# A change to a kernel

A Trainium2 kernel in raw Bass. Each change is traced through the code before it is run; then its result is given, and at the end why.

## The inputs

From the reference program:

~~~python
kernel_name = 'mk_gnn_ffn_d2_gnn_r32_2df3e9'
~~~

The reference program's inputs, by name, type and shape:

~~~text
x: float32 [3125, 256]
src: int32 [53125]
dst: int32 [53125]
edge_weight1: float32 [53125, 1]
L0_gnn_Wq: float32 [256, 256]
L0_gnn_Wk: float32 [256, 256]
L0_gnn_Wv: float32 [256, 256]
L0_gnn_Wp: float32 [256, 256]
L0_gnn_bp: float32 [256]
L0_gnn_ln1_g: float32 [256]
L0_gnn_ln1_b: float32 [256]
L0_gnn_ln2_g: float32 [256]
L0_gnn_ln2_b: float32 [256]
L0_gnn_W1: float32 [256, 1024]
L0_gnn_b1: float32 [1024]
L0_gnn_W2: float32 [1024, 256]
L0_gnn_b2: float32 [256]
L0_ffn_router_w: float32 [8, 256]
L0_ffn_w1: float32 [8, 256, 256]
L0_ffn_b1: float32 [8, 256]
L0_ffn_w2: float32 [8, 256, 256]
L0_ffn_b2: float32 [8, 256]
L1_gnn_W0: float32 [256, 256]
L1_gnn_b0: float32 [256]
L1_gnn_g0: float32 [256]
L1_gnn_beta0: float32 [256]
L1_gnn_W1: float32 [256, 256]
L1_gnn_b1: float32 [256]
L1_gnn_g1: float32 [256]
L1_gnn_beta1: float32 [256]
L1_ffn_Wr: float32 [256, 8]
L1_ffn_br: float32 [8]
L1_ffn_ln_g: float32 [8, 256]
L1_ffn_ln_b: float32 [8, 256]
L1_ffn_W1: float32 [8, 256, 1024]
L1_ffn_b1: float32 [8, 1024]
L1_ffn_W2: float32 [8, 1024, 256]
L1_ffn_b2: float32 [8, 256]
~~~

## The kernel

This version passes the check below. Parts that the changes do not touch are left out, as marked.

~~~python
import math
import numpy as np
import concourse.bass as bass
from concourse import mybir
from contextlib import ExitStack
F32 = mybir.dt.float32
F16 = mybir.dt.float16
I32 = mybir.dt.int32
U16 = mybir.dt.uint16
ALU = mybir.AluOpType
ACT = mybir.ActivationFunctionType
AX = mybir.AxisListType
ALL_MAX = bass.bass_isa.ReduceOp.max
P = 128
N = 3125
D = 256
KD = D // P
NT = -(-N // P)
# ... lines 19 to 24 left out
HEADS, HD = 8, 32
FFN = 1024
EPS = 1e-5
NEXP, TOPK = 8, 2
BT = 256
# ... lines 30 to 35 left out
GK = -(-(NT * -(-ET // GT) + 2 * GTURN) // P)
# ... lines 37 to 45 left out
HS = 2 * QS
CHUNK = 6
WITHIN = "a window's tiles lie within the edges"
C_IDENT = 0
C_IOTA = C_IDENT + P
C_TRI = C_IOTA + P
C_ONES = C_TRI + P
# ... lines 53 to 55 left out
C_RANK = C_TRASH + NT * TOPK
C_TILE1 = C_RANK + NT * NEXP
C_TILER = C_TILE1 + ETP
C_WCOL = C_TILER + ETP
# ... lines 60 to 88 left out
    def __init__(self, eng, sem):
        self.eng, self.sem, self.n = eng, sem, 0
# ... lines 91 to 94 left out
def over_tiles(eng, step, count=NT):
    step(0, 0, 0, True, False)
    step(1, 1, 0, True, False)
    with eng.Fori(1, (count - 1) // 2) as i:
        step(2 * i, 0, i, False, False)
        step(2 * i + 1, 1, i, False, False)
    step(count - 1, 0, (count - 1) // 2, False, True)
# ... lines 102 to 121 left out
def wait_if(eng, sem, value):
    if not isinstance(value, int) or value > 0:
        eng.wait_ge(sem, value)
# ... lines 125 to 134 left out
        def _(pool):
            for lo, hi in runs:
                pool.sem_clear(range(lo, hi))
SOFTWARE = (["amax_kv_in"] + [f"kv_in{r}" for r in range(GTURN)] +
            [f"scattered{layer}_{g}" for layer in range(2) for g in range(NGRP)] + [f"y_in{n}" for n in range(NT)])
def at(i, n=1):
    return bass.ds(i, n)
# ... lines 142 to 144 left out
    nc, ST = k["nc"], k["ST"]
# ... lines 146 to 149 left out
        step = s.enter_context(nc.semaphore("ln_step" + tag))
        var_ready = s.enter_context(nc.semaphore("ln_var_ready" + tag))
        std_ready = s.enter_context(nc.semaphore("ln_std_ready" + tag))
        block = s.enter_context(nc.Block())
# ... lines 154 to 166 left out
            link(dve.scalar_tensor_tensor(out=k["NMR"][:], in0=msum, scalar=-0.5, in1=k["RSTD"][:],
                                          op0=ALU.mult, op1=ALU.mult))
        @block.scalar
        def _(act):
            act.wait_ge(var_ready, 1)
            act.activation(std, var, ACT.Sqrt, bias=k["EPSC"][:, 0:1]).then_inc(std_ready, 1)
def load_and_group(k):
    nc, a, C, ST = k["nc"], k["a"], k["C"], k["ST"]
    TC = ETP // TCH
    ident, ones = C[:, C_IDENT:C_IDENT + P], C[:, C_ONES:C_ONES + P]
    with ExitStack() as s:
        def sb(name, shape, dt=F32):
            return s.enter_context(nc.sbuf_tensor(name, shape, dt))
        def sem(name):
            return s.enter_context(nc.semaphore(name))
# ... lines 182 to 201 left out
        pD = s.enter_context(nc.psum_tensor("p_dst", [TC, TCH, P], F32))
# ... lines 203 to 211 left out
        step = sem("group_step")
        block = s.enter_context(nc.Block())
# ... lines 214 to 229 left out
        def _(pool):
            pool.memset(k["EPSC"][:], EPS)
            pool.memset(k["ST"][:, NT, :], 0.0)
            pool.memset(k["R"][:], 0.0)
            pool.memset(k["X"][:, NT, :], 0.0)
# ... lines 235 to 344 left out
def adjacency(k):
    nc, a, C = k["nc"], k["a"], k["C"]
    ENG = mybir.EngineType
    TURN = 4
    with ExitStack() as s:
        def sb(name, shape, dt=F32):
            return s.enter_context(nc.sbuf_tensor("adj_" + name, shape, dt))
        def sem(name):
            return s.enter_context(nc.semaphore("adj_" + name))
# ... lines 354 to 360 left out
        count_in, step, summed = sem("count_in"), sem("step"), sem("summed")
# ... lines 362 to 371 left out
        block = s.enter_context(nc.Block())
# ... lines 373 to 393 left out
        def _(dve):
# ... lines 395 to 416 left out
            wide = [P, CHUNK, P]
# ... lines 418 to 491 left out
def normalise(eng, k, out, rows, n):
    return eng.tensor_scalar(out, rows, column(k["RSTD"], n), column(k["NMR"], n), ALU.mult, ALU.add)
def heads(ap):
    return ap.rearrange("p (h c) -> p h c", c=HD + 1)
def qkv(k):
    nc, a, C, X, QX = k["nc"], k["a"], k["C"], k["X"], k["QX"]
    finish_ln(k, "0")
    ident = C[:, C_IDENT:C_IDENT + P]
    with ExitStack() as s:
        def sb(name, shape, dt=F32):
            return s.enter_context(nc.sbuf_tensor(name, shape, dt))
        def sem(name):
            return s.enter_context(nc.semaphore(name))
# ... lines 505 to 512 left out
        pT = [s.enter_context(nc.psum_tensor(f"p_hT{b}", [P, KD, P], F32)) for b in range(2)]
        pQ = [s.enter_context(nc.psum_tensor(f"p_q{b}", [P, 2 * D], F32)) for b in range(2)]
        pKV = [s.enter_context(nc.psum_tensor(f"p_kv{b}", [P, 2 * D], F32)) for b in range(2)]
        w_in, h_ready, turned, hT_ready = sem("w_in"), sem("h_ready"), sem("turned"), sem("hT_ready")
        mm_done, q_copied, squared, kv_ready = sem("mm_done"), sem("q_copied"), sem("squared"), sem("kv_ready")
# ... lines 518 to 520 left out
        block = s.enter_context(nc.Block())
        kv_rows = a["kv"].rearrange("(t p) d -> t p d", p=P)
        @block.sync
        def _(sp):
            sp.dma_start(w[:], a["w_qkv"]).then_inc(w_in, 16)
            def step(n, b, i, first, last):
                sp.wait_ge(kv_ready, n + 1)
                sp.dma_start(kv_rows[at(n)], kv[b][:]).then_inc(kv_stored[b], 16)
            over_tiles(sp, step)
            sp.wait_ge(kv_stored[0], 16 * ((NT + 1) // 2))
            sp.wait_ge(kv_stored[1], 16 * (NT // 2))
# ... lines 532 to 578 left out
        def _(pool):
            pool.memset(k["ACC"][:], 0.0)
            wide = [P, NT + 1, P]
            pool.tensor_tensor(k["WHERE"][:], C[:, C_IOTA:C_IOTA + P].unsqueeze(1).to_broadcast(wide),
                               C[:, C_WBASE:C_WBASE + NT + 1].unsqueeze(2).to_broadcast(wide), ALU.add)
            pool.wait_ge(most_ready, 1)
            pool.partition_all_reduce(mostall[:], most[:], P, ALL_MAX).then_inc(all_ready, 1)
# ... lines 586 to 608 left out
        def _(pe):
            def turn(n, b):
                pe.wait_ge(h_ready, n + 1)
                wait_if(pe, hT_ready, n - 1)
                for c in range(KD):
                    mm = pe.transpose(pT[b][:, c, :], hs[b][:, c * P:(c + 1) * P], ident)
                mm.then_inc(turned, 1)
# ... lines 616 to 635 left out
def attention_edges(k):
    nc, a, C, QX, ACC = k["nc"], k["a"], k["C"], k["QX"], k["ACC"]
    ident, where = C[:, C_IDENT:C_IDENT + P], k["WHERE"]
    ENG = mybir.EngineType
    RING = GTURN
    with ExitStack() as s:
        def sb(name, shape, dt=F32):
            return s.enter_context(nc.sbuf_tensor(name, shape, dt))
        def sem(name):
            return s.enter_context(nc.semaphore(name))
# ... lines 646 to 656 left out
        pT = [s.enter_context(nc.psum_tensor(f"p_turned{q}", [P, 4, P], F32)) for q in range(2)]
# ... lines 658 to 660 left out
        oh_ready, turned, oht_ready, q_ready = sem("oh_ready"), sem("oh_turned"), sem("oht_ready"), sem("q_ready")
# ... lines 662 to 664 left out
        block = s.enter_context(nc.Block())
# ... lines 666 to 674 left out
        def _(sp):
            def step(u, r, i, first):
                t, _ = group_of(nc, ENG.SP, k["GROUPS"], u)
                if not first:
                    sp.wait_ge(kv_in[r], 16 * GT * i)
                    sp.sem_inc(tally, 1)
                sp.dma_start(idx[r][:], a["src"][:, at(t, GT)]).then_inc(idx_in[r], 16)
            n = over_pairs_of_tiles(sp, step)
        @block.gpsimd
        def _(pool):
            def step(u, r, i, first):
                wait_if(pool, wv_ready, u + 1 - RING)
                pool.wait_ge(idx_in[r], 16 * (i + 1))
                pool.sem_inc(tally, 1)
                for j in range(GT):
                    pool.indirect_dma_start(kv[r][:, j, :], None, a["kv"], bass.IndirectOffsetOnAxis(
                        ap=idx[r][:, j:j + 1], axis=0)).then_inc(kv_in[r], 16)
            over_pairs_of_tiles(pool, step)
# ... lines 693 to 764 left out
        def _(pe):
            def turn(u, r, q):
                pe.wait_ge(oh_ready, u + 1)
                wait_if(pe, oht_ready, u - 1)
                for j in range(GT):
                    mm = pe.transpose(pT[q][:, j, :], oh[r][:, j, :], ident)
                mm.then_inc(turned, 1)
# ... lines 772 to 785 left out
            def step(u, r, i, first):
                q = r % 2
                spread_q(u + 2, q)
                turn(u + 3, (r + 3) % RING, 1 - q)
                if not (first and r < 2):
                    sum_up(u - 2, (r - 2) % RING, q, u - 1)
# ... lines 792 to 800 left out
def attention_max(k):
    nc, a, C, QX = k["nc"], k["a"], k["C"], k["QX"]
    ident, iota = C[:, C_IDENT:C_IDENT + P], C[:, C_IOTA:C_IOTA + P]
    FAR = 1e30
    with ExitStack() as s:
        def sb(name, shape, dt=F32):
            return s.enter_context(nc.sbuf_tensor("amax_" + name, shape, dt))
        def sem(name):
            return s.enter_context(nc.semaphore("amax_" + name))
# ... lines 810 to 812 left out
        cand, best = sb("candidates", [P, HEADS, P]), sb("best", [P, HEADS])
        most = sb("most", [P, NT + 1, HEADS])
        pT = s.enter_context(nc.psum_tensor("amax_p_turned", [P, 4 * P], F32))
# ... lines 816 to 818 left out
        oh_ready, turned, oht_ready, q_ready = sem("oh_ready"), sem("turned"), sem("oht_ready"), sem("q_ready")
        cand_ready, cand_turned, tile_done, step = (sem("cand_ready"), sem("cand_turned"), sem("tile_done"),
                                                    sem("step"))
        block = s.enter_context(nc.Block())
# ... lines 823 to 841 left out
        def _(dve):
            STEPS = 7
            def tile(v, g, j):
# ... lines 845 to 860 left out
                wide = [P, HEADS, P]
                dve.tensor_tensor(cand[:], pen[:].unsqueeze(1).to_broadcast(wide),
                                  score[:].unsqueeze(2).to_broadcast(wide), ALU.add).then_inc(cand_ready, 1)
# ... lines 864 to 877 left out
        def _(pe):
            def tile(v, g, j):
                _, w = group_of(nc, mybir.EngineType.PE, k["GROUPS"], g)
                pe.wait_ge(oh_ready, v + 1)
                pe.transpose(pT[:, 0:P], oh[:], ident).then_inc(turned, 1)
# ... lines 883 to 889 left out
def attention_out(k):
    nc, a, C, X, ACC, R, ST = k["nc"], k["a"], k["C"], k["X"], k["ACC"], k["R"], k["ST"]
    ident = C[:, C_IDENT:C_IDENT + P]
    with ExitStack() as s:
        def sb(name, shape, dt=F32):
            return s.enter_context(nc.sbuf_tensor(name, shape, dt))
        def sem(name):
            return s.enter_context(nc.semaphore(name))
# ... lines 898 to 901 left out
        part = [sb(f"proj_part{b}", [P, D]) for b in range(2)]
        pT = [s.enter_context(nc.psum_tensor(f"p_attn_turned{b}", [P, 4, P], F32)) for b in range(2)]
        pO = [s.enter_context(nc.psum_tensor(f"p_proj{b}", [P, 4 * P], F32)) for b in range(2)]
        w_in, step_done, o_ready, turned = sem("proj_w_in"), sem("rec_step"), sem("attn_ready"), sem("attn_turned")
        oT_ready, mm_done, part_ready, r_ready = (sem("attn_t_ready"), sem("proj_done"), sem("part_ready"),
                                                  sem("r_ready"))
        block = s.enter_context(nc.Block())
        @block.sync
        def _(sp):
            sp.dma_start(w[:], a["w_p"]).then_inc(w_in, 16)
            sp.dma_start(bp[:], a["rows0"][:, 0, :]).then_inc(w_in, 16)
        @block.vector
        def _(dve):
# ... lines 915 to 917 left out
            def divide(n, b):
                wait_if(dve, turned, n - 1)
# ... lines 920 to 923 left out
            def step(n, b, i, first, last):
                if not last:
                    divide(n + 2, b)
                dve.wait_ge(mm_done, n + 1)
                dve.scalar_tensor_tensor(out=part[b][:].unsqueeze(1), in0=X[:, at(n), :], scalar=column(k["RSTD"], n),
                                         in1=pO[b][:, 0:D].unsqueeze(1), op0=ALU.mult,
                                         op1=ALU.add).then_inc(part_ready, 1)
                dve.wait_ge(part_ready, n + 1)
                dve.scalar_tensor_tensor(out=R[:, at(n), :], in0=part[b][:].unsqueeze(1), scalar=column(k["NMR"], n),
                                         in1=bp[:].unsqueeze(1), op0=ALU.add, op1=ALU.add).then_inc(r_ready, 1)
# ... lines 934 to 937 left out
            dve.wait_ge(w_in, 32)
            over_tiles(dve, step)
        @block.scalar
        def _(act):
            def step(n, b, i, first, last):
                act.wait_ge(turned, n + 1)
                wait_if(act, mm_done, n - 1)
                act.copy(oT[b][:], pT[b][:, 0:KD, :]).then_inc(oT_ready, 1)
            over_tiles(act, step)
        @block.tensor
        def _(pe):
            def turn(n, b):
                pe.wait_ge(o_ready, n + 1)
                wait_if(pe, oT_ready, n - 1)
                for c in range(KD):
                    mm = pe.transpose(pT[b][:, c, :], o[b][:, c * P:(c + 1) * P], ident)
                mm.then_inc(turned, 1)
            def step(n, b, i, first, last):
                if not last:
                    turn(n + 1, 1 - b)
                pe.wait_ge(oT_ready, n + 1)
                wait_if(pe, part_ready, n - 1)
                for c in range(KD):
                    mm = pe.matmul(pO[b][:, 0:D], oT[b][:, c, :], w[:, c, :], start=(c == 0), stop=(c == KD - 1))
                mm.then_inc(mm_done, 1)
            turn(0, 0)
            pe.wait_ge(w_in, 32)
            over_tiles(pe, step)
def ffn_blocks(k):
    nc, a, C, R, ST = k["nc"], k["a"], k["C"], k["R"], k["ST"]
    ident = C[:, C_IDENT:C_IDENT + P]
    hidden = FFN
    HC, BR = hidden // P, BT // P
# ... lines 971 to 976 left out
    with ExitStack() as s:
        def sb(what, shape, dt=F32):
            return s.enter_context(nc.sbuf_tensor("ffn" + what, shape, dt))
        def sem(what):
            return s.enter_context(nc.semaphore("ffn" + what))
        pack = sb("_weights", [P, SIZE])
        rows = [sb(f"_rows{b}", [P, BR, D]) for b in range(2)]
        tT = [sb(f"_turned{b}", [P, KD, BT]) for b in range(2)]
        hid = [sb(f"_hidden{b}", [P, HC, BT]) for b in range(2)]
        y = [sb(f"_y{b}", [P, BR, D]) for b in range(2)]
        gb = sb("_affine_rows", [P, 2, D])
        pT = s.enter_context(nc.psum_tensor("ffn_p_turned", [P, KD, BT], F32))
        pH = [s.enter_context(nc.psum_tensor(f"ffn_p_hidden{c}", [P, 4 * P], F32)) for c in range(NH)]
        pY = [[s.enter_context(nc.psum_tensor(f"ffn_p_y{b}{r}", [P, 4 * P], F32)) for r in range(BR)]
              for b in range(2)]
        pack_in, gb_in = sem("_pack_in"), sem("_gb_in")
        rows_ready, turned, tT_ready = sem("_rows_ready"), sem("_turned_done"), sem("_tt_ready")
        hidden_done, gelu_done, y_done = sem("_hidden_done"), sem("_gelu_done"), sem("_y_done")
        y_ready, fin, norm, scaled = sem("_y_ready"), sem("_finish"), sem("_norm"), sem("_scaled")
        block = s.enter_context(nc.Block())
        @block.sync
        def _(sp):
            sp.dma_start(gb[:], a["rows0"][:, 1:3, :]).then_inc(gb_in, 16)
            sp.dma_start(pack[:], a["ffn"][0]).then_inc(pack_in, 16)
        @block.vector
        def _(dve):
            def prepare(j, b):
# ... lines 1004 to 1008 left out
                wide = [P, BR, D]
# ... lines 1010 to 1014 left out
            def copy_turned(j, b):
                dve.wait_ge(turned, j + 1)
                wait_if(dve, hidden_done, HC * (j - 1))
                dve.tensor_copy(tT[b][:], pT[:]).then_inc(tT_ready, 1)
# ... lines 1019 to 1038 left out
        def _(act):
            def step(j, b, i, first, last):
                if not first:
                    act.wait_ge(y_done, j - 1)
                for h in range(HC):
                    act.wait_ge(hidden_done, HC * j + h + 1)
                    act.activation(hid[b][:, h, :], pH[h % NH][:, 0:BT], ACT.Gelu,
                                   bias=pack[:, B1 + h:B1 + h + 1]).then_inc(gelu_done, 1)
            act.activation(y[0][:, 0, 0:1], k["EPSC"][:], ACT.Gelu)
            over_tiles(act, step, BLOCKS)
        @block.tensor
        def _(pe):
            def turn(j, b):
                pe.wait_ge(rows_ready, j + 1)
                wait_if(pe, tT_ready, j)
                for r in range(BR):
                    for c in range(KD):
                        mm = pe.transpose(pT[:, c, r * P:(r + 1) * P], rows[b][:, r, c * P:(c + 1) * P], ident)
                mm.then_inc(turned, 1)
            def step(j, b, i, first, last):
                pe.wait_ge(tT_ready, j + 1)
                for h in range(HC):
                    c = h % NH
                    wait_if(pe, gelu_done, HC * j + h + 1 - (NH if h >= NH else 0) - (0 if h >= NH else h + 1))
                    for d in range(KD):
                        lo = W1 + d * hidden + h * P
                        mm = pe.matmul(pH[c][:, 0:BT], pack[:, lo:lo + P], tT[b][:, d, :], start=(d == 0),
                                       stop=(d == KD - 1))
                    mm.then_inc(hidden_done, 1)
                if not last:
                    turn(j + 1, 1 - b)
                wait_if(pe, y_ready, j - 1)
                for h in range(HC):
                    pe.wait_ge(gelu_done, HC * j + h + 1)
                    for r in range(BR):
                        mm = pe.matmul(pY[b][r][:, 0:D], hid[b][:, h, r * P:(r + 1) * P],
                                       pack[:, W2 + h * D:W2 + (h + 1) * D], start=(h == 0), stop=(h == HC - 1))
                mm.then_inc(y_done, 1)
# ... lines 1077 to 1082 stand in the diff
    ffn_blocks(k)
    finish_ln(k, "2")
    with ExitStack() as s:
        gb = s.enter_context(nc.sbuf_tensor("ln2_rows", [P, 2, D], F32))
# ... lines 1087 to 1099 stand in the diff
                for n in range(part.start, part.stop):
# ... lines 1101 to 1111 stand in the diff
            link = Chain(dve, step_done)
# ... lines 1113 to 1119 stand in the diff
                for n in range(part.start, part.stop):
# ... lines 1121 to 1128 stand in the diff
        def sb(name, shape, dt=F32):
# ... lines 1130 to 1138 stand in the diff
        member, cum, slot = sb("member", bytok), k["RUN"], sb("slot", byexp)
        before = sb("before", bytok)
        ends, adj, binc, cnt = k["ENDS"], k["ADJ"], k["BINC"], sb("cnt", [P, NEXP])
# ... lines 1142 to 1182 stand in the diff
                link(dve.tensor_tensor(k["RSTD2"][:], k["NMR2"][:], k["VAR"][:], ALU.mult))
            link(dve.tensor_reduce(top[:], lg[:], AX.X, ALU.max))
            dve.tensor_tensor(lg[:], lg[:], wide(top[:]), ALU.subtract).then_inc(diff_ready, 1)
            dve.wait_ge(exp_ready, 1)
            link(dve.tensor_reduce(wsum[:], prob[:], AX.X, ALU.add))
            link(dve.reciprocal(wsum[:], wsum[:]))
            link(dve.tensor_tensor(prob[:], prob[:], wide(wsum[:]), ALU.mult))
            ranks = C[:, C_RANK:C_RANK + NT * NEXP].rearrange("p (t e) -> p t e", e=NEXP)
            for m, hit in ((m1, hit1), (m2, hit2)):
                link(dve.tensor_reduce(m[:], prob[:], AX.X, ALU.max))
                link(dve.tensor_tensor(cand[:], prob[:], wide(m[:]), ALU.is_equal))
                link(dve.tensor_tensor(cand[:], cand[:], ranks, ALU.mult))
                link(dve.tensor_reduce(rank[:], cand[:], AX.X, ALU.max))
                link(dve.tensor_tensor(hit[:], ranks, wide(rank[:]), ALU.is_equal))
# ... lines 1197 to 1218 left out
            link(dve.scalar_tensor_tensor(out=adj[:], in0=adj[:], scalar=float(BT), in1=ends[:, 0:NEXP], op0=ALU.mult,
# ... lines 1220 to 1224 left out
            link(dve.tensor_tensor(slot[:], before[:].rearrange("p e t -> p t e"),
                                   adj[:].unsqueeze(1).to_broadcast(byexp), ALU.add))
            for j, hit in ((0, hit1), (1, hit2)):
                link(dve.tensor_tensor(hit[:], hit[:], slot[:], ALU.mult))
                link(dve.tensor_reduce(where[:, :, j], hit[:], AX.X, ALU.add))
            link(dve.tensor_tensor(k["SLOT"][:], where[:],
                                   C[:, C_TRASH:C_TRASH + NT * TOPK].rearrange("p (t j) -> p t j", j=TOPK), ALU.add))
            link(dve.tensor_copy(pairs[:], binc[0:1, NEXP - 1:NEXP]))
# ... lines 1233 to 1265 stand in the diff
            pe.matmul(pTot[:, 0:NEXP * NT], ones, members, start=True, stop=True).then_inc(sums_ready, 1)
def second_ln(k):
    nc = k["nc"]
    with ExitStack() as s:
        std = s.enter_context(nc.sbuf_tensor("std2", [P, NT + 1], F32))
        std_ready, step = s.enter_context(nc.semaphore("std2_ready")), s.enter_context(nc.semaphore("ln2_step"))
        block = s.enter_context(nc.Block())
        @block.scalar
        def _(act):
            act.activation(std[:], k["RSTD2"][:], ACT.Sqrt, bias=k["EPSC"][:, 0:1]).then_inc(std_ready, 1)
        @block.vector
        def _(dve):
            link = Chain(dve, step)
            dve.wait_ge(std_ready, 1)
            link(dve.reciprocal(std[:], std[:]))
            link(dve.tensor_tensor(k["RSTD2"][:], k["RSTD"][:], std[:], ALU.mult))
            link(dve.tensor_tensor(k["NMR2"][:], k["NMR"][:], std[:], ALU.mult))
class Order:
    def __init__(self, k, stack, tag, p_keys, p_rows):
        nc = k["nc"]
        self.k, self.p_keys, self.p_rows = k, p_keys, p_rows
        def sb(name, shape, dt=F32):
            return stack.enter_context(nc.sbuf_tensor(tag + name, shape, dt))
# ... lines 1289 to 1294 left out
        self.first, self.by = sb("first_tile", [1, NB]), sb("needed_by", [1, NGRP, NB])
        self.need, self.need_i = sb("need", [1, NGRP]), sb("need_i", [1, NGRP], I32)
        self.step, self.diag_ready, self.keys_ready, self.hit_ready, self.rows_done, self.ready = (
            stack.enter_context(nc.semaphore(tag + what)) for what in
            ("step", "diag_ready", "keys_ready", "hit_ready", "rows_done", "ready"))
    def vector(self, dve):
        k, C = self.k, self.k["C"]
        link = Chain(dve, self.step)
        pid, ident = C[:, C_WCOL:C_WCOL + 1], C[:, C_IDENT:C_IDENT + P]
# ... lines 1304 to 1307 left out
        link(dve.scalar_tensor_tensor(out=self.cut[:, 1, :], in0=self.cut[:, 0, :], scalar=-float(BT), in1=ends,
                                      op0=ALU.add, op1=ALU.min))
# ... lines 1310 to 1317 left out
        link(dve.scalar_tensor_tensor(out=self.tiles[:], in0=self.expert[:, 0:1].to_broadcast([P, 2]), scalar=-float(NT),
                                      in1=self.count[:], op0=ALU.mult, op1=ALU.add))
        link(dve.tensor_scalar(self.tiles[:], self.tiles[:], 0.0, float(NT - 1), ALU.max, ALU.min))
        link(dve.tensor_scalar(self.key[:], self.tiles[:, 0:1], float(P), pid, ALU.mult, ALU.add))
        link(dve.scalar_tensor_tensor(out=self.key[:], in0=self.past[:], scalar=float(64 * P), in1=self.key[:],
                                      op0=ALU.mult, op1=ALU.add))
        dve.tensor_scalar(self.diag[:], ident, self.key[:, 0:1], None, ALU.mult).then_inc(self.diag_ready, 1)
        link(dve.scalar_tensor_tensor(out=self.tiles[:, 1:2], in0=self.past[:], scalar=float(P), in1=self.tiles[:, 1:2],
                                      op0=ALU.mult, op1=ALU.add))
# ... lines 1327 to 1330 left out
        link(dve.scalar_tensor_tensor(out=self.word[:], in0=self.expert[:], scalar=64.0, in1=pid, op0=ALU.mult,
                                      op1=ALU.add))
# ... lines 1333 to 1348 left out
    def tensor(self, pe):
        ones = self.k["C"][:, C_ONES:C_ONES + P]
        pe.wait_ge(self.diag_ready, 1)
        pe.matmul(self.p_keys[:, 0:NB], ones, self.diag[:, 0:NB], start=True, stop=True).then_inc(self.keys_ready, 1)
        pe.wait_ge(self.hit_ready, 1)
        pe.matmul(self.p_rows[0:1, 0:NB], self.word[:, 0:1], self.hit[:], start=True, stop=True)
        pe.matmul(self.p_rows[0:1, NB:2 * NB], self.tiles[:, 1:2], self.hit[:], start=True, stop=True)
        pe.matmul(self.p_rows[0:1, 2 * NB:3 * NB], self.group[:, 0:1], self.hit[:], start=True,
                  stop=True).then_inc(self.rows_done, 1)
# ... lines 1358 to 1362 left out
def experts(k, layer):
    nc, a, C, X, ST = k["nc"], k["a"], k["C"], k["X"], k["ST"]
    ident = C[:, C_IDENT:C_IDENT + P]
    hidden, affine, name, tag = (D, FFN)[layer], layer == 1, f"experts{layer}", f"experts{layer}_"
    HC, BR = hidden // P, BT // P
# ... lines 1368 to 1372 left out
    RING = 8
    with ExitStack() as s:
        def sb(what, shape, dt=F32):
            return s.enter_context(nc.sbuf_tensor(tag + what, shape, dt))
        def sem(what):
            return s.enter_context(nc.semaphore(tag + what))
# ... lines 1379 to 1382 left out
        tT = [sb(f"turned{b}", [P, KD, BT]) for b in range(2)]
# ... lines 1384 to 1388 left out
        pT = s.enter_context(nc.psum_tensor(tag + "p_turned", [P, KD, BT], F32))
        pH = [s.enter_context(nc.psum_tensor(f"{tag}p_hidden{c}", [P, 4 * P], F32)) for c in range(NH)]
        pY = [[s.enter_context(nc.psum_tensor(f"{tag}p_y{b}{r}", [P, 4 * P], F32)) for r in range(BR)]
              for b in range(2)]
        rows_in = [sem(f"rows_in{b}") for b in range(2)]
        turned, tT_ready = sem("turned_done"), sem("tt_ready")
# ... lines 1395 to 1397 left out
        slots_ready, first_done, x_ready, stored = sem("slots_ready"), sem("first_done"), sem("x_ready"), sem("stored")
# ... lines 1399 to 1404 left out
        block = s.enter_context(nc.Block())
# ... lines 1406 to 1412 left out
        def _(sp):
            def load_rows(j, b, used):
                slot, e = block_of(nc, mybir.EngineType.SP, k, j)
                group = sp.value_load(k["WHEN"][0:1, at(j)], min_val=1, max_val=NGRP)
                wait_if(sp, turned, used)
# ... lines 1418 to 1430 left out
            def step(j, b, i, first, last):
                e = load_rows(j, b, j - 1)
                if not first:
                    sp.wait_ge(y_done, j - 1)
                    sp.sem_inc(tally, 1)
                    sp.dma_start(pack[b][:, 0:G], a[name][at(e), :, 0:G].squeeze(0)).then_inc(pack_in[b], 16)
                    store(j - 2, b, j - 1)
                load_rest(e, b)
# ... lines 1439 to 1451 left out
            if layer:
                whole = N // P
                for lo in range(0, whole, 6):
                    hi = min(lo + 6, whole)
                    sp.wait_ge(x_ready, hi)
                    sp.dma_start(a["out"][lo * P:hi * P, :].rearrange("(t p) d -> p t d", p=P),
                                 X[:, lo:hi, :]).then_inc(stored, 16)
                sp.wait_ge(x_ready, NT)
# ... lines 1460 to 1540 left out
        def _(act):
            def step(j, b, i, first, last):
                if not first:
                    act.wait_ge(y_done, j - 1)
                for h in range(HC):
                    act.wait_ge(hidden_done, HC * j + h + 1)
                    act.activation(hid[b][:, h, :], pH[h % NH][:, 0:BT], ACT.Gelu,
                                   bias=pack[b][:, B1 + h:B1 + h + 1]).then_inc(gelu_done, 1)
            act.activation(warm[:], k["EPSC"][:], ACT.Gelu)
            over_blocks(act, step)
        @block.tensor
        def _(pe):
            def turn(j, b):
                pe.wait_ge(rows_in[b], 16 * (half[0] + 1))
                wait_if(pe, tT_ready, j)
                for r in range(BR):
                    for c in range(KD):
                        mm = pe.transpose(pT[:, c, r * P:(r + 1) * P], rows[b][:, r, c * P:(c + 1) * P], ident)
                mm.then_inc(turned, 1)
            def step(j, b, i, first, last):
# ... lines 1561 to 1563 left out
                for h in range(HC):
                    c = h % NH
                    wait_if(pe, gelu_done, HC * j + h + 1 - (NH if h >= NH else 0) - (0 if h >= NH else h + 1))
                    for d in range(KD):
                        lo = W1 + d * hidden + h * P
# ... lines 1569 to 1599 left out
def gnn_layer(k, layer):
    nc, a, C, X, R, ST = k["nc"], k["a"], k["C"], k["X"], k["R"], k["ST"]
    ident, ones = C[:, C_IDENT:C_IDENT + P], C[:, C_ONES:C_ONES + P]
    tag = f"gnn{layer}_"
    HALVES = ((HS // P, NT - HS // P), (0, HS // P))
    RING = 4
    with ExitStack() as outer:
        brows = outer.enter_context(nc.sbuf_tensor(tag + "brows", [P, 3, D], F32))
        with ExitStack() as s:
            def sb(name, shape, dt=F32):
                return s.enter_context(nc.sbuf_tensor(tag + name, shape, dt))
            def sem(name):
                return s.enter_context(nc.semaphore(tag + name))
# ... lines 1613 to 1616 left out
            wide = [sb(f"counts_wide{b}", [P, HS]) for b in range(2)]
            total = [sb(f"column_sums{h}", [P, HS]) for h in range(2)] if layer == 0 else None
            pB = [s.enter_context(nc.psum_tensor(f"{tag}p{b}", [P, 4 * P], F32)) for b in range(8)]
            w_in, raw_in = sem("w_in"), [sem(f"counts_in{r}") for r in range(RING)]
            wide_ready, wide_used, summed = sem("counts_ready"), sem("counts_used"), sem("summed")
            z_ready, turned, zT_ready = sem("z_ready"), sem("turned"), sem("zt_ready")
# ... lines 1623 to 1631 left out
            pT, pY, pD = pB[6], pB[7], pB[7]
# ... lines 1633 to 1638 left out
            def _(sp):
                sp.dma_start(w[:], a[f"w_g{layer}"]).then_inc(w_in, 16)
                sp.dma_start(brows[:], a[f"rows_g{layer}"]).then_inc(w_in, 16)
# ... lines 1642 to 1652 left out
            def _(act):
# ... lines 1654 to 1657 left out
                def widen(g, r, b, turn):
                    act.wait_ge(raw_in[r], turn)
# ... lines 1660 to 1662 left out
                    act.copy(wide[b][:], raw[r][:].rearrange("p q s -> p (q s)")).then_inc(wide_ready, 1)
                def copy_turned(n, b):
                    act.wait_ge(turned, n + 1)
                    wait_if(act, y_done, n - 1)
                    act.copy(zT[b][:], pT[:, 0:D].rearrange("p (c t) -> p c t", c=KD)).then_inc(zT_ready, 1)
# ... lines 1668 to 1687 left out
            def _(dve):
                link = Chain(dve, step)
                def make_z(n, b):
                    wait_if(dve, turned, n - 1)
                    if layer == 0:
                        normalise(dve, k, z[b][:].unsqueeze(1), X[:, at(n), :], n).then_inc(z_ready, 1)
                    else:
                        dve.tensor_copy(z[b][:].unsqueeze(1), R[:, at(n), :]).then_inc(z_ready, 1)
                def take_y(n):
                    dve.wait_ge(y_done, n + 1)
                    dve.tensor_copy(y[:, at(n), :], pY[:, 0:D].unsqueeze(1)).then_inc(y_ready, 1)
                def add_up(g, h, b):
                    if layer == 0:
                        dve.wait_ge(wide_ready, g + 1 + RING)
                        dve.wait_ge(summed, g + 2)
                        dve.tensor_tensor(total[h][:], total[h][:], wide[b][:], ALU.add).then_inc(summed, 1)
                def take_half(h):
                    lo, count = HALVES[h]
# ... lines 1706 to 1746 left out
            def _(pool):
# ... lines 1748 to 1750 left out
                pool.wait_ge(w_in, 32)
                with pool.Fori(0, NT) as n:
                    pool.wait_ge(y_ready, n + 1)
                    pool.wait_ge(z_ready, n + 1)
                    pool.tensor_tensor(R[:, at(n), :], y[:, at(n), :], brows[:, 0:1, :], ALU.add).then_inc(biased, 1)
            @block.tensor
            def _(pe):
                def turn(n, b):
                    pe.wait_ge(z_ready, n + 1)
                    wait_if(pe, zT_ready, n)
                    for c in range(KD):
                        mm = pe.transpose(pT[:, c * P:(c + 1) * P], z[b][:, c * P:(c + 1) * P], ident)
                    mm.then_inc(turned, 1)
                def times_w(n, b):
                    pe.wait_ge(zT_ready, n + 1)
                    wait_if(pe, y_ready, n)
                    for c in range(KD):
                        mm = pe.matmul(pY[:, 0:D], zT[b][:, c, :], w[:, c, :], start=(c == 0), stop=(c == KD - 1))
                    mm.then_inc(y_done, 1)
# ... lines 1770 to 1796 left out
                pe.wait_ge(w_in, 32)
                times_w(0, 0)
# ... lines 1799 to 1802 left out
                        step_of(2 * i + 2, h, 0, False, False)
                    step_of(NT - 2, h, 1, False, False)
                    step_of(NT - 1, h, 0, False, True)
                    degrees(h)
        finish_ln(k, f"_gnn{layer}")
        with ExitStack() as s:
            def sem(name):
# ... lines 1810 to 1818 stand in the diff
                    dve.wait_ge(normed, c + 1)
                    dve.tensor_tensor(R[:, part, :], R[:, part, :], brows[:, 1:2, :].to_broadcast([P, CH, D]),
                                      ALU.mult).then_inc(scaled, 1)
                    dve.wait_ge(scaled, c + 1)
                    dve.tensor_tensor(R[:, part, :], R[:, part, :], brows[:, 2:3, :].to_broadcast([P, CH, D]),
                                      ALU.add).then_inc(shifted, 1)
                if layer == 1:
                    for c, part in chunks_:
                        dve.wait_ge(silu_done, c + 1)
                        dve.tensor_tensor(X[:, part, :], X[:, part, :], R[:, part, :], ALU.add).then_inc(x_ready, 1)
                        dve.wait_ge(x_ready, c + 1)
                        for n in range(part.start, part.stop):
                            dve.bn_stats(ST[:, n, :], X[:, n, :])
            @block.scalar
            def _(act):
                def normed_chunk(part):
                    for n in range(part.start, part.stop):
                        ins = act.activation(R[:, n, :], R[:, n, :], ACT.Identity, bias=k["NMR"][:, n:n + 1],
                                             scale=k["RSTD"][:, n:n + 1])
                    ins.then_inc(normed, 1)
                normed_chunk(chunks_[0][1])
                for c, part in chunks_:
                    if c + 1 < len(chunks_):
# ... lines 1842 to 1847 stand in the diff
def chunks(w):
    r, c = w.shape
    return np.ascontiguousarray(w.reshape(r // P, P, c).transpose(1, 0, 2))
def spread(row):
    return np.ascontiguousarray(np.broadcast_to(row.reshape(1, -1), (P, row.size)))
def cols(row):
    return np.ascontiguousarray(row.reshape(-1, P).T)
def expert_packs(w1, b1, g, b, w2, b2):
    out = []
    for e in range(len(w1)):
        out.append(np.concatenate([chunks(w1[e]).reshape(P, -1), chunks(w2[e]).reshape(P, -1), cols(b1[e]),
                                   cols(g[e]), cols(b[e]), spread(b2[e])], axis=1))
    return np.stack(out)
def layout(inputs):
# ... lines 1862 to 1867 left out
    return {
# ... lines 1869 to 1883 left out
        "rows_g1": np.stack([spread(i["L1_gnn_" + n]) for n in ("b1", "g1", "beta1")], 1),
    }
def program(nc, a):
    with ExitStack() as life:
        k = {"nc": nc, "a": a}
        def keep(name, shape, dt=F32, until=life):
            k[name] = until.enter_context(nc.sbuf_tensor(name + "_kept", shape, dt))
        for name in SOFTWARE:
            k[name] = life.enter_context(nc.semaphore(name))
        keep("X", [P, NT + 1, D])
        keep("C", [P, C_END])
        keep("ST", [P, NT + 1, 6])
        keep("VAR", [P, NT + 1])
# ... lines 1897 to 1902 stand in the diff
            with ExitStack() as att:
                keep("DST", [P, ETP], F32, att)
                keep("SRC", [P, ETP], I32, att)
                keep("BIAS", [P, ETP], F32, att)
                keep("FLAG", [P, 1], F32, att)
                keep("MAXRUNS", [1, 2], I32, att)
                keep("GROUPS", [1, NG], I32, att)
                keep("GTURNS", [1, 1], I32, att)
                keep("WTAB", [1, 3 * (NW + 2)], I32, att)
                load_and_group(k)
                adjacency(k)
                keep("ACC", [P, NT + 1, VW], F32, att)
                keep("QX", [P, NT + 1, QW], F32, att)
# ... lines 1916 to 1941 left out
~~~

## The check

Each version is built for the chip and then run in the instruction-level simulator with its race detector on. The run must end, and the outputs must be finite and agree with the reference within bounds. A version can fail by a data race, a semaphore race, a deadlock, NaN or inf, wrong values, a read of memory that it has not written, or a refusal by the build. The simulator fills memory that was never written with NaN and refuses most reads of bytes that still belong to an earlier tile. The race detector takes semaphore waits and drains, with what follows from them, as order. Queue order serves between TensorE's matmuls and transposes, except in the row-tile case below; on another engine it does not order a compute instruction's write after an earlier compute instruction's read, whatever the distance. It also counts as data races, when nothing orders them, two engines on one PSUM bank and 32-partition quadrant, reads included; two matmuls from different row tiles of one tiling mode into one bank and quadrant; and two Pool instructions in which different Q7 cores both read or both write the same 16 partitions, the cores being counted from each operand's start partition. A wait on an engine's compute instruction covers its earlier compute instructions. Most reads of SBUF or PSUM bytes last written under another tensor's name are refused, padding included.

## Change 1, to the kernel above

~~~diff
--- before.py
+++ after.py
@@ -1077,6 +1077,55 @@
             turn(0, 0)
             pe.wait_ge(pack_in, 16)
             over_tiles(pe, step, BLOCKS)
+class Logits:
+    def __init__(self, k, stack, layer, chunks_):
+        nc = k["nc"]
+        self.k, self.layer, self.chunks = k, layer, chunks_
+        tag = f"logits{layer}_"
+        def sem(name):
+            return stack.enter_context(nc.semaphore(tag + name))
+        self.router = stack.enter_context(nc.sbuf_tensor(tag + "w", [P, KD, NEXP], F32))
+        self.tT = [stack.enter_context(nc.sbuf_tensor(f"{tag}turned{b}", [P, KD, P], F32)) for b in range(2)]
+        self.pT = [stack.enter_context(nc.psum_tensor(f"{tag}p_turned{b}", [P, 4, P], F32)) for b in range(2)]
+        self.pL = stack.enter_context(nc.psum_tensor(tag + "p_raw", [P, 4 * P], F32))
+        self.w_in, self.turned, self.tT_ready, self.times_w, self.done = (
+            sem("w_in"), sem("turned"), sem("tt_ready"), sem("times_w"), sem("done"))
+    def sync(self, sp):
+        sp.dma_start(self.router[:], self.k["a"][f"router{self.layer}"]).then_inc(self.w_in, 16)
+    def tensor(self, pe, x_ready):
+        X, C = self.k["X"], self.k["C"]
+        ident, ones = C[:, C_IDENT:C_IDENT + P], C[:, C_ONES:C_ONES + P]
+        def turn(n):
+            for c, part in self.chunks:
+                if n == part.start:
+                    pe.wait_ge(x_ready, c + 1)
+            wait_if(pe, self.tT_ready, n - 1)
+            for c in range(KD):
+                mm = pe.transpose(self.pT[n % 2][:, c, :], X[:, n, c * P:(c + 1) * P], ident)
+            mm.then_inc(self.turned, 1)
+        def times_w(n):
+            pe.wait_ge(self.tT_ready, n + 1)
+            for c in range(KD):
+                mm = pe.matmul(self.pL[:, NEXP * n:NEXP * (n + 1)], self.tT[n % 2][:, c, :], self.router[:, c, :],
+                               start=(c == 0), stop=(c == KD - 1))
+            mm.then_inc(self.times_w, 1)
+        pe.wait_ge(self.w_in, 16)
+        for c in range(KD):
+            mm = pe.matmul(self.pL[:, NEXP * NT:NEXP * (NT + 1)], ones, self.router[:, c, :], start=(c == 0),
+                           stop=(c == KD - 1))
+        turn(0)
+        for n in range(NT):
+            if n + 1 < NT:
+                turn(n + 1)
+            times_w(n)
+    def scalar(self, act, part):
+        for n in range(part.start, part.stop):
+            act.wait_ge(self.turned, n + 1)
+            wait_if(act, self.times_w, n - 1)
+            act.copy(self.tT[n % 2][:], self.pT[n % 2][:, 0:KD, :]).then_inc(self.tT_ready, 1)
+    def finish(self, act):
+        act.wait_ge(self.times_w, NT)
+        act.copy(self.k["RAW"][:].rearrange("p t e -> p (t e)"), self.pL[:, 0:NEXP * (NT + 1)])
 def ffn(k):
     nc, a, X, R, ST = k["nc"], k["a"], k["X"], k["R"], k["ST"]
     finish_ln(k, "1")
@@ -1087,13 +1136,18 @@
         gb_in, normed = s.enter_context(nc.semaphore("ln2_rows_in")), s.enter_context(nc.semaphore("normed"))
         step_done, x_ready = s.enter_context(nc.semaphore("ffn_step")), s.enter_context(nc.semaphore("ffn_x_ready"))
         b_added = s.enter_context(nc.semaphore("ln2_b_added"))
+        chunks_ = [(c, slice(lo, hi)) for c, (lo, hi) in enumerate(((0, 6), (6, 12), (12, 17), (17, 22), (22, NT)))]
+        logits = Logits(k, s, 0, chunks_)
         block = s.enter_context(nc.Block())
-        CH = 5
-        chunks_ = [(c, slice(CH * c, CH * c + CH)) for c in range(NT // CH)]
-        wide = [P, CH, D]
+        def wide(part):
+            return [P, part.stop - part.start, D]
         @block.sync
         def _(sp):
             sp.dma_start(gb[:], a["rows0"][:, 3:5, :]).then_inc(gb_in, 16)
+            logits.sync(sp)
+        @block.tensor
+        def _(pe):
+            logits.tensor(pe, x_ready)
         @block.scalar
         def _(act):
             for c, part in chunks_:
@@ -1101,11 +1155,15 @@
                     ins = act.activation(R[:, n, :], R[:, n, :], ACT.Identity, bias=k["NMR"][:, n:n + 1],
                                          scale=k["RSTD"][:, n:n + 1])
                 ins.then_inc(normed, 1)
+                if c:
+                    logits.scalar(act, chunks_[c - 1][1])
+            logits.scalar(act, chunks_[-1][1])
+            logits.finish(act)
         @block.gpsimd
         def _(pool):
             pool.wait_ge(gb_in, 16)
             for c, part in chunks_:
-                pool.tensor_tensor(X[:, part, :], X[:, part, :], gb[:, 1:2, :].to_broadcast(wide),
+                pool.tensor_tensor(X[:, part, :], X[:, part, :], gb[:, 1:2, :].to_broadcast(wide(part)),
                                    ALU.add).then_inc(b_added, 1)
         @block.vector
         def _(dve):
@@ -1113,7 +1171,7 @@
             dve.wait_ge(gb_in, 16)
             for c, part in chunks_:
                 dve.wait_ge(normed, c + 1)
-                link(dve.tensor_tensor(R[:, part, :], R[:, part, :], gb[:, 0:1, :].to_broadcast(wide), ALU.mult))
+                link(dve.tensor_tensor(R[:, part, :], R[:, part, :], gb[:, 0:1, :].to_broadcast(wide(part)), ALU.mult))
                 dve.wait_ge(b_added, c + 1)
                 dve.tensor_tensor(X[:, part, :], X[:, part, :], R[:, part, :], ALU.add).then_inc(x_ready, 1)
                 dve.wait_ge(x_ready, c + 1)
@@ -1121,8 +1179,8 @@
                     dve.bn_stats(ST[:, n, :], X[:, n, :])
     finish_ln(k, "3")
 def moe_route(k, layer):
-    nc, a, C, X = k["nc"], k["a"], k["C"], k["X"]
-    ident, tri, ones = (C[:, c:c + P] for c in (C_IDENT, C_TRI, C_ONES))
+    nc, a, C = k["nc"], k["a"], k["C"]
+    tri, ones = (C[:, c:c + P] for c in (C_TRI, C_ONES))
     byexp, bytok = [P, NT, NEXP], [P, NEXP, NT]
     tag = f"route{layer}_"
     with ExitStack() as s:
@@ -1130,9 +1188,7 @@
             return s.enter_context(nc.sbuf_tensor(tag + name, shape, dt))
         def sem(name):
             return s.enter_context(nc.semaphore(tag + name))
-        router, rbias = sb("w", [P, KD, NEXP]), sb("b", [P, NT * NEXP])
-        tok = [sb(f"tok{b}", [P, D]) for b in range(2)]
-        tT = [sb(f"tok_turned{b}", [P, KD, P]) for b in range(2)]
+        rbias = sb("b", [P, NT * NEXP])
         lg, prob, cand, hit1, hit2 = (sb(n, byexp) for n in ("logits", "prob", "cand", "hit1", "hit2"))
         top = sb("top", [P, NT])
         m1, m2, rank, wsum = (sb(n, [P, NT]) for n in ("first", "second", "rank", "wsum"))
@@ -1142,41 +1198,29 @@
         blki, blk, nought = sb("blk_i", [P, NEXP], I32), sb("blk", [P, NEXP]), sb("zero", [P, NEXP])
         where = sb("where", [P, NT, TOPK])
         pairs = sb("pairs", [1, 1], I32)
-        pT = [s.enter_context(nc.psum_tensor(f"{tag}p_turned{b}", [P, 4, P], F32)) for b in range(2)]
-        pL = [s.enter_context(nc.psum_tensor(f"{tag}p_logits{b}", [P, 4 * P], F32)) for b in range(2)]
         pPre = s.enter_context(nc.psum_tensor(tag + "p_prefix", [P, 4 * P], F32))
         pTot = s.enter_context(nc.psum_tensor(tag + "p_total", [P, 4 * P], F32))
-        w_in, tok_ready, turned, tT_ready = sem("w_in"), sem("tok_ready"), sem("turned"), sem("tt_ready")
-        mm_done, lg_ready, step_done = sem("mm_done"), sem("lg_ready"), sem("step")
+        w_in, step_done = sem("w_in"), sem("step")
         diff_ready, exp_ready, cnt_ready, sums_ready = (sem("diff_ready"), sem("exp_ready"), sem("cnt_ready"),
                                                         sem("sums_ready"))
         block = s.enter_context(nc.Block())
         @block.sync
         def _(sp):
-            sp.dma_start(router[:], a[f"router{layer}"]).then_inc(w_in, 16)
             if layer == 1:
                 sp.dma_start(rbias[:], a["rbias1"]).then_inc(w_in, 16)
         @block.vector
         def _(dve):
-            def token(n, b):
-                wait_if(dve, turned, n - 1)
-                normalise(dve, k, tok[b][:].unsqueeze(1), X[:, at(n), :], n).then_inc(tok_ready, 1)
-            def step(n, b, i, first, last):
-                if not last:
-                    token(n + 2, b)
-                dve.wait_ge(mm_done, n + 1)
-                dve.tensor_copy(lg[:, at(n), :], pL[b][:, 0:NEXP].unsqueeze(1)).then_inc(lg_ready, 1)
             def wide(v):
                 return v.unsqueeze(2).to_broadcast(byexp)
             dve.memset(nought[:], 0.0)
             dve.memset(ends[:], 0.0)
-            token(0, 0)
-            token(1, 1)
-            over_tiles(dve, step)
             link = Chain(dve, step_done)
-            dve.wait_ge(lg_ready, NT)
+            link(dve.tensor_tensor(lg[:], k["RAW"][:, 0:NT, :], wide(k["RSTD"][:, 0:NT]), ALU.mult))
+            link(dve.tensor_tensor(cand[:], k["RAW"][:, NT:NT + 1, :].to_broadcast(byexp), wide(k["NMR"][:, 0:NT]),
+                                   ALU.mult))
+            link(dve.tensor_tensor(lg[:], lg[:], cand[:], ALU.add))
             if layer == 1:
-                dve.wait_ge(w_in, 32)
+                dve.wait_ge(w_in, 16)
                 link(dve.tensor_tensor(lg[:].rearrange("p t e -> p (t e)"), lg[:].rearrange("p t e -> p (t e)"),
                                        rbias[:], ALU.add))
                 link(dve.tensor_tensor(k["NMR2"][:], k["RSTD"][:], k["RSTD"][:], ALU.mult))
@@ -1233,33 +1277,10 @@
             link(dve.tensor_scalar(k["EPAIRS"][:], pairs[:], 1, None, ALU.arith_shift_right))
         @block.scalar
         def _(act):
-            def step(n, b, i, first, last):
-                act.wait_ge(turned, n + 1)
-                wait_if(act, mm_done, n - 1)
-                act.copy(tT[b][:], pT[b][:, 0:KD, :]).then_inc(tT_ready, 1)
-            over_tiles(act, step)
             act.wait_ge(diff_ready, 1)
             act.activation(prob[:], lg[:], ACT.Exp).then_inc(exp_ready, 1)
         @block.tensor
         def _(pe):
-            def turn(n, b):
-                pe.wait_ge(tok_ready, n + 1)
-                wait_if(pe, tT_ready, n - 1)
-                for c in range(KD):
-                    mm = pe.transpose(pT[b][:, c, :], tok[b][:, c * P:(c + 1) * P], ident)
-                mm.then_inc(turned, 1)
-            def step(n, b, i, first, last):
-                if not last:
-                    turn(n + 1, 1 - b)
-                pe.wait_ge(tT_ready, n + 1)
-                wait_if(pe, lg_ready, n - 1)
-                for c in range(KD):
-                    mm = pe.matmul(pL[b][:, 0:NEXP], tT[b][:, c, :], router[:, c, :], start=(c == 0),
-                                   stop=(c == KD - 1))
-                mm.then_inc(mm_done, 1)
-            turn(0, 0)
-            pe.wait_ge(w_in, 16 * (1 + layer))
-            over_tiles(pe, step)
             pe.wait_ge(cnt_ready, 1)
             members = member[:].rearrange("p e t -> p (e t)")
             pe.matmul(pPre[:, 0:NEXP * NT], tri, members, start=True, stop=True)
@@ -1810,9 +1831,17 @@
                 return s.enter_context(nc.semaphore(tag + name))
             normed, scaled, shifted, silu_done = sem("normed"), sem("scaled"), sem("shifted"), sem("silu_done")
             x_ready = sem("x_ready")
+            chunks_ = [(c, slice(5 * c, 5 * c + 5)) for c in range(NT // 5)]
+            logits = Logits(k, s, 1, chunks_) if layer == 1 else None
             block = s.enter_context(nc.Block())
+            if layer == 1:
+                @block.sync
+                def _(sp):
+                    logits.sync(sp)
+                @block.tensor
+                def _(pe):
+                    logits.tensor(pe, x_ready)
             CH = 5
-            chunks_ = [(c, slice(CH * c, CH * c + CH)) for c in range(NT // CH)]
             @block.vector
             def _(dve):
                 for c, part in chunks_:
@@ -1842,6 +1871,11 @@
                         normed_chunk(chunks_[c + 1][1])
                     act.wait_ge(shifted, c + 1)
                     act.activation(R[:, part, :], R[:, part, :], ACT.Silu).then_inc(silu_done, 1)
+                    if layer == 1 and c:
+                        logits.scalar(act, chunks_[c - 1][1])
+                if layer == 1:
+                    logits.scalar(act, chunks_[-1][1])
+                    logits.finish(act)
         if layer == 1:
             finish_ln(k, "5")
 SCRATCH = [("groups", (NG,), I32), ("adj", (NW, NQ, WD, QS), U16), ("kv", (NT * P, KVW), F32), ("slots_in", (NSLOT + 2 * BT, D), F32), ("slots_out", (NSLOT + 2 * BT, D), F32)]
@@ -1897,6 +1931,7 @@
         keep("RSTD", [P, NT + 1])
         keep("NMR", [P, NT + 1])
         keep("EPSC", [P, 1])
+        keep("RAW", [P, NT + 1, NEXP])
         with ExitStack() as gnn:
             keep("R", [P, NT + 1, D], F32, gnn)
             keep("INVDEG", [P, NT], F32, gnn)
~~~

### Trace

1. Hunks in the diff's order.
- New class `Logits`: SBUF `router` [P,2,8] and `tT` x2; PSUM `pT` x2 (one bank each) and `pL` (one bank); semaphores `w_in, turned, tT_ready, times_w, done`.
- `ffn`: chunks become (0,6),(6,12),(12,17),(17,22),(22,25); `wide` becomes a function; a tensor queue is added; `logits.scalar` and `logits.finish` join the scalar queue, and the pool and vector broadcasts use `wide(part)`.
- `moe_route`: the token loop, its buffers, its four PSUM banks and its semaphores go; the logits come from `RAW`, `RSTD` and `NMR`; the `w_in` wait falls from 32 to 16.
- `gnn_layer`, second block: `chunks_` moves up; for layer 1 there are sync and tensor queues and `logits.scalar` inside the scalar loop.
- `program`: `keep("RAW", [P, NT + 1, NEXP])`, 26 * 8 * 4 = 832 bytes per partition.

2. Algebra. NT = ceil(3125/128) = 25. The old token was `rows * RSTD + NMR`, so its product with the router is RSTD * (X W) + NMR * (column sums of W). The `ones` matmul over both `c` puts the column sums on every partition in columns 200:208, and `moe_route` forms `RAW[0:NT]*RSTD + RAW[NT]*NMR`. The two expressions agree.

3. PSUM `pL`. 208 fp32 columns are 832 bytes, inside a bank. Is an earlier tile's sum lost when a later group starts in the same bank? The Trainium skill's PSUM page says a first matmul clears the bits of the bank, not the data. Each group issues its `c = 0` and `c = 1` matmuls adjacently; only the end of a group is followed by another group's start. The transposes between groups go to `pT`, other banks. The finished columns stay, so this closes.

4. Buffer rotation. `turn(n)` rewrites `pT[n % 2]` after `tT_ready >= n - 1`, meaning copies 0..n-2 are done; copy n-2 was the last reader. Copy n rewrites `tT[n % 2]` after `times_w >= n - 1`, so the matmuls of n-2 are done. At n = 0 and 1 `wait_if` emits nothing and nothing is outstanding. At n = 24 the waits are 23 and 23. `finish` waits `times_w` 25, which also covers the earlier `ones` matmuls, before reading columns 0:208, all written. ScalarE reads one `pT` bank while TensorE writes the other.

5. Does the `ffn` version progress? Scalar queue: normed chunk 0; normed chunk 1, then copies of chunk 0; normed chunk 2, then copies of chunk 1; and so on. The vector loop there is a single loop: chunk c waits `normed` c+1 and `b_added` c+1 and ends with `x_ready`. Copies of chunk 0 (n = 0..5) need `turned` up to 6, hence `x_ready` 1, hence `normed` 1, already given. At the boundary, copy 5 needs `turn(5)`, which PE issues before `times_w(4)`. PE then issues `turn(6)`, needing `x_ready` 2, hence `normed` 2, already issued. Copy 6 needs `times_w` 5, met by n = 4's matmuls after copy 4. The last chunk, n = 22..24, is copied after all five `normed`. This block terminates.

6. Ordering of X in `ffn`. PE reads tile n only after `x_ready` c+1, which the vector add into `X[:, part, :]` increments. Pool's write of that chunk precedes it through `b_added`. After that only `bn_stats` reads X. No race shows.

7. `moe_route`. With the router DMA gone, `w_in` gets 16 in layer 1 from `rbias` alone, and the wait is 16. `lg`, `cand` and `lg` again are chained with `link`. The operands are SBUF tensors with broadcasts, written before: `RAW` by `finish` in the preceding part, under its own name. The removed waits on `lg_ready` guarded copies that are gone too.

8. `gnn_layer`, layer 1. Does the same interleaving progress here? The vector queue differs: its first loop, `for c, part in chunks_:`, holds `dve.wait_ge(normed, c + 1)`, the multiply and the add with `shifted`. Then, at the indentation of that `for`, stands `if layer == 1:` with a second `for c, part in chunks_:` that waits `silu_done` and increments `x_ready`. So the first `x_ready` comes only after all five trips of the first loop, and the fifth trip needs `normed` 5.

9. Scalar queue by hand, layer 1:
- Before the loop: `normed_chunk` 0, `normed` reaches 1.
- c = 0: `normed_chunk` 1, `normed` 2; wait `shifted` 1; Silu on chunk 0, `silu_done` 1; `c` is 0, so no copies.
- c = 1: `normed_chunk` 2, `normed` 3; wait `shifted` 2, which vector gives after its second trip; Silu on chunk 1, `silu_done` 2; then `logits.scalar(act, chunks_[0][1])`, whose first instruction is `act.wait_ge(self.turned, 1)`.

10. Who raises `turned` to 1? PE's `turn(0)`: n = 0 equals `part.start` of chunk 0, so `pe.wait_ge(x_ready, 1)` comes first. Who raises `x_ready`? Only vector's second loop.

Vector, with `normed` at 3, finishes trips c = 0, 1, 2 of the first loop and stops at c = 3 on `dve.wait_ge(normed, 4)`. `normed` 4 comes from `normed_chunk` 3, which scalar issues at c = 2, behind the `turned` wait of step 9.

11. Could another queue break it? Pool and sync have no increment of `normed`, `x_ready` or `turned` in the printed block; sync only loads the router. PE issues the `ones` matmuls once `w_in` is 16 and then stands at `x_ready` 1. The Trainium skill's PSUM page calls the ScalarE and VectorE queues strict FIFO, so `normed_chunk` 3 cannot pass the wait. The cycle is scalar on `turned` 1, PE on `x_ready` 1, vector on `normed` 4, scalar. It holds on every schedule.

The passing code had no such edge: its scalar loop waited only on `shifted`, which the first vector loop gives.

12. Remaining places. In this second block the eight `pB` banks belong to the inner stack already closed, so three banks fit. `CH = 5` still agrees with `slice(5 * c, 5 * c + 5)`. For layer 0 `logits` is None and every use is under `layer == 1`. `done` is never used and harms nothing. The SBUF total cannot be formed from the printed lines; the growth is small (832 bytes kept, about 4 KiB of temporary `tT`).

13. Weighing. Layer 0's `ffn` interleaving works because vector adds into X chunk by chunk in one loop. The same interleaving was put in `gnn_layer`, where vector shifts all five chunks before it adds any into X. That deadlock is certain. No race, refusal or wrong value was found ahead of it. The forecast is a deadlock in the second block of `gnn_layer` with layer 1.

Verdict before the run: it deadlocks (chance of passing: 3 in 100).

### Result

The version deadlocked.

~~~text
DeadlockException: Deadlock detected!
simulate(): machine quiescent with 54 timeline(s) still parked — deadlock:
  core 0 I-10021: parked on SemWait { wait: SyncWait { sync_type: semaphore, id: 97, ant_name: Some("barrier_Pool_Activation_PE_DVE_SP_release"), wait_mode: sem_ge_imm, wait_value: Some(1), wait_reg: None }, receive_overhead_ns: 0 }
  core 0 I-10023: parked on SemWait { wait: SyncWait { sync_type: semaphore, id: 96, ant_name: Some("barrier_Pool_Activation_PE_DVE_SP_gather"), wait_mode: sem_ge_imm, wait_value: Some(4), wait_reg: None }, receive_overhead_ns: 8 }
  core 0 I-9684: parked on SemWait { wait: SyncWait { sync_type: semaphore, id: 245, ant_name: Some("gnn1_x_ready"), wait_mode: sem_ge_imm, wait_value: Some(1), wait_reg: None }, receive_overhead_ns: 29 }
  core 0 I-9851: parked on SemWa
~~~

## Trying a fix

Step 10 found this fault. The message's `gnn1_x_ready` with wait_value 1 is PE's `pe.wait_ge(x_ready, c + 1)` in `turn(0)`. The barrier entries are another matter, and the last entry is cut. With vector's two loops left as they are, scalar must issue every `normed_chunk` before its first `turned` wait.

~~~diff
--- before.py
+++ after.py
@@ -1872,8 +1872,7 @@
                     act.wait_ge(shifted, c + 1)
                     act.activation(R[:, part, :], R[:, part, :], ACT.Silu).then_inc(silu_done, 1)
-                    if layer == 1 and c:
-                        logits.scalar(act, chunks_[c - 1][1])
                 if layer == 1:
-                    logits.scalar(act, chunks_[-1][1])
+                    for c, part in chunks_:
+                        logits.scalar(act, part)
                     logits.finish(act)
         if layer == 1:
~~~

Scalar now gives `normed` 5 and `silu_done` 5 while waiting only on `shifted`, so both vector loops can finish and PE gets each `x_ready`. The 25 copies keep their order and their counts, and no space is added. Layer 1's routing from `RAW` now runs for the first time. The remaining risk is a race reported late, or a near tie between experts flipped by the new rounding. Both weigh little against a closed cycle. Chance of passing: 88 in 100.

The patched version passed the check.

The pass confirms that the ring is gone and, in the simulator, that the outputs with layer 1's routing from `RAW` agree with the reference within the bounds; the patched version was not run on a chip. The patch cures the fault but gives up scalar's copies between later Silus. It also puts every copy after the last Silu, which is more than the ring asks: vector's first loop needs only `normed` 5 from scalar, which is issued at c = 3.

## Why change 1 failed

The deciding rule is that an unmet wait holds everything behind it on its engine. A skill page states it for ScalarE and VectorE (strict FIFO), so a chip would hang on the same semaphores; not run. In the kernel before the change no queue in this block waited on `turned`, and scalar's printed wait was `shifted`, which the first vector loop gives.

The trace in hindsight. The forecast was right, by the right cause. Steps 8 to 11 decided it, and they hold. The ring lies in the layer 1 instance of this block, not in the `ffn` block that step 5 found free of a cycle. One figure is false: step 12 puts the temporary `tT` at about 4 KiB, but its two buffers of KD * P * 4 = 1024 bytes per partition make 2 KiB in each block that builds a `Logits`; the verdict did not rest on it. The pass of the patched version also closes, in the simulator, the question of step 3 about several groups in `pL`. Step 7 leaned on unprinted lines for the order of `RAW` before `moe_route` in layer 1; the pass agrees with it.

To carry over. When work that waits on a later stage is interleaved into one engine's loop, check that the engine producing that stage does so inside the matching loop, not after a whole pass that still needs later trips of the waiting engine.
